# A change to a kernel

A Trainium2 kernel in raw Bass. Each change is traced through the code before it is run; then its result is given, and at the end why.

## The inputs

The reference program's inputs, by name, type and shape:

~~~text
L0_attn_x: float32 [2, 1024, 256]
L0_attn_Wq: float32 [256, 256]
L0_attn_Wk: float32 [256, 256]
L0_attn_Wv: float32 [256, 256]
L0_attn_Wo: float32 [256, 256]
L0_ffn_router_w: float32 [256, 16]
L0_ffn_W1: float32 [16, 256, 512]
L0_ffn_W2: float32 [16, 512, 256]
L1_attn_Wq_down: float32 [256, 48]
L1_attn_q_norm_w: float32 [48]
L1_attn_Wq_up: float32 [48, 2048]
L1_attn_Wq_rope: float32 [256, 1024]
L1_attn_Wkv_down: float32 [256, 64]
L1_attn_kv_norm_w: float32 [64]
L1_attn_Wk_up: float32 [64, 2048]
L1_attn_Wv_up: float32 [64, 2048]
L1_attn_Wk_rope: float32 [256, 1024]
L1_attn_Wout: float32 [2048, 256]
L1_ffn_base_w: float32 [256, 256]
L1_ffn_base_b: float32 [256]
L1_ffn_router_w: float32 [8, 256]
L1_ffn_router_b: float32 [8]
L1_ffn_lora_A: float32 [8, 256, 16]
L1_ffn_lora_B: float32 [8, 16, 256]
~~~

## The kernel

This version passes the check below. Parts that the changes do not touch are left out, as marked.

~~~python
from contextlib import ExitStack
import numpy as np
import concourse.bass as bass
from concourse import mybir
F32 = mybir.dt.float32
F32R = mybir.dt.float32r
I32 = mybir.dt.int32
U32 = mybir.dt.uint32
ALU = mybir.AluOpType
ACT = mybir.ActivationFunctionType
AX_X = mybir.AxisListType.X
AX_XY = mybir.AxisListType.XY
P = 128
BATCH, SEQ, D = 2, 1024, 256
NT = BATCH * SEQ // P
TB = SEQ // P
KD = D // P
# ... lines 18 to 20 left out
NTILE = 48
assert NTILE >= NT * TOP + NE - 1 and NTILE % 2 == 0
ROWS = NT * P + P
NB4 = 4
H0, DH0 = 16, 16
HG = 4
# ... lines 27 to 34 left out
LE, LR = 8, 16
# ... lines 36 to 38 left out
C_ID, C_ONE, C_TRI, C_LOW, C_IOTA, C_TILE = 0, 128, 256, 384, 512, 528
C_EPS = C_TILE + NTILE + 2
# ... lines 41 to 43 left out
class Sem:
    def __init__(self, handle, each, rep, pool_dma):
        self.handle, self.base = handle, each * rep + (0 if pool_dma else 1)
    def at(self, n):
        return self.base + n
def bcast(ap, axis, n):
    ap = ap.unsqueeze(axis)
    shape = list(ap.shape)
    shape[axis] = n
    return ap.to_broadcast(shape)
class Core:
    def __init__(self, nc, ctx):
        self.nc, self.ctx = nc, ctx
        self.handles = {}
        self.fresh = []
    def sb(self, ctx, name, shape, dt=F32):
        return ctx.enter_context(self.nc.sbuf_tensor(name, shape, dt))
    def sem(self, name, each=0, rep=0, pool_dma=False):
        if name not in self.handles:
            self.handles[name] = self.ctx.enter_context(self.nc.semaphore(name))
            if not pool_dma:
                self.fresh.append(self.handles[name])
        return Sem(self.handles[name], each, rep, pool_dma)
    def credit(self, sp):
        for handle in self.fresh:
# ... lines 69 to 85 stand in the diff
    s_in = g.sem("x_moved", 16, 0)
    s_c = g.sem("loaded_constants")
    s_z = g.sem("zeros_made")
    s_zd = g.sem("zero_tile_stored")
    with nc.Block() as block:
        @block.sync
        def _(sp):
            g.credit(sp)
            sp.dma_start(g.X[:, :, :], dram["x"].rearrange("(t p) d -> p t d", p=P)).then_inc(s_in.handle, 16)
            sp.dma_start(g.C[:, :], dram["const"]).then_inc(s_c.handle, 16)
# ... lines 96 to 98 left out
            sp.wait_ge(s_c.handle, s_c.at(16))
        @block.vector
        def _(dve):
            dve.memset(g.Z[:, :], 0.0).then_inc(s_z.handle, 1)
# ... lines 103 to 108 stand in the diff
    s_rw = S("loaded_router", 16)
    s_mv, s_sd, s_rs = norm_sems(g, 2 * rep)
    s_xn, s_xtp, s_xtc = S("xn_tile", NT), S("xnT_in_psum", NT), S("xnT_copied", NT)
    s_lgp, s_lgc = S("logits_in_psum", NT), S("logits_copied", NB4)
# ... lines 113 to 116 left out
    s_pos, s_ei, s_ri, s_po = S("slots", NB4), S("tile_experts", 1), S("tile_rows", 1), S("out_rows", 1)
    s_tz, s_zt = S("tail_rows", 1), S("tails_zeroed", 16 * NE)
    s_sc = S("rows_scattered", 32 * NT, pool_dma=True)
    s_xs = [S(f"slots_loaded{u}", 16 * (NTILE // 2 + 1)) for u in range(2)]
    s_tap, s_tac = S("slotsT_in_psum", NTILE + 2), S("slotsT_copied", NTILE + 2)
    s_h, s_hs = S("hidden_in_psum", NTILE), S("hidden", NTILE)
# ... lines 123 to 131 stand in the diff
        sb = lambda name, shape, dt=F32: g.sb(ctx, f"moe{rep}_{name}", shape, dt)
        W2 = sb("W2", [P, NE, KF, D])
        RW = sb("RW", [P, KD, NE])
        XT = sb("XT", [P, BT, KD, P])
# ... lines 136 to 142 left out
        MS = sb("MS", [P, NB4 + 1, NE])
        BASE = sb("BASE", [P, NE])
# ... lines 145 to 151 stand in the diff
        TP = sb("TP", [P, 2, NE // 2 + NE])
        TZF, TZ = sb("TZF", [1, NE]), sb("TZ", [1, NE], I32)
        CM = sb("CM", [1, NTILE + 2, NE])
        EF, EC, ES, R1, R2, R3 = (sb(n, [1, NTILE + 2]) for n in ("EF", "EC", "ES", "R1", "R2", "R3"))
        EI, RI = (sb(n, [1, NTILE + 2], I32) for n in ("EI", "RI"))
# ... lines 157 to 170 stand in the diff
            with engine.Fori(first, end) as e:
                row = engine.value_load(TZ[0:1, bass.ds(e, 1)], min_val=0, max_val=NE * ROWS - P)
                engine.dma_start(g.XG[bass.ds(row, P), :], g.Z[:, :]).then_inc(s_zt.handle, 16)
        with nc.Block() as block:
            @block.sync
            def _(sp):
                g.credit(sp)
                sp.dma_start(RW[:, :, :], dram["router_w"]).then_inc(s_rw.handle, 16)
# ... lines 179 to 196 left out
            def _(dve):
# ... lines 198 to 280 left out
                for u in range(2):
                    dve.wait_ge(s_tap.handle, s_tap.at(u + 1))
                    dve.tensor_copy(ST[:, u], bank(u)[:, 0:KD * P].rearrange("p (k s) -> p k s", s=P)).then_inc(s_tac.handle, 1)
                with dve.Fori(0, NTILE // 2) as i:
# ... lines 285 to 287 left out
                        dve.tensor_copy(HT[:, u], bank(4 + u)[:, :].rearrange("p (k s) -> p k s", s=P)).then_inc(s_thc.handle, 1)
                    for u in range(2):
# ... lines 290 to 309 stand in the diff
                for t in range(NT):
                    act.wait_ge(s_xtp.handle, s_xtp.at(t + 1))
# ... lines 312 to 335 left out
            def _(pe):
                ident = g.C[:, C_ID:C_ID + P]
                tri, one = g.C[:, C_TRI:C_TRI + P], g.C[:, C_ONE:C_ONE + P]
# ... lines 339 to 412 left out
            def _(pool):
                for t in range(NT):
                    if t % BT == 0:
                        pool.wait_ge(s_pos.handle, s_pos.at(t // BT + 1))
                        pool.wait_ge(s_xn.handle, s_xn.at(t + BT))
# ... lines 418 to 432 stand in the diff
    s_mv, s_sd, s_rs = norm_sems(g, 1)
    s_xn, s_xtp, s_xtc, s_vp, s_vc = S("xn_tile"), S("xnT_in_psum"), S("xnT_copied"), S("values_in_psum"), S("values_copied")
    s_suf, s_lp, s_lc = S("later_tiles"), S("later_in_psum"), S("later_copied")
    s_pj, s_hi, s_lo, s_rows = S("qk_in_psum"), S("high_parts"), S("low_parts"), S("rows_placed")
    s_sh, s_mx, s_mb, s_mt, s_nm, s_e0 = S("rough_scores"), S("piece_max"), S("block_max"), S("maxT_in_psum"), S("max_rows"), S("later_weight")
    s_st, s_p, s_cut, s_v = S("scores"), S("probs"), S("later_keys_cut"), S("values_added")
    s_oc, s_bt, s_f1, s_f2, s_rc, s_ao = S("outT_copied"), S("out_in_psum"), S("later_part"), S("out_sum"), S("out_denominator"), S("out_rows")
    s_atp, s_atc, s_wo, s_x = S("outrowsT_in_psum"), S("outrowsT_copied"), S("projected"), S("x_updated")
    NG = BATCH * NG0
    HB = SEQ // 2
# ... lines 443 to 459 left out
    NPC0 = sum(1 for p in pieces if p[0] == 0)
# ... lines 461 to 464 left out
    begin = {s: sum(per_slot[a] for a in ordered[:n]) for n, s in enumerate(ordered)}
    def pieces_at(G, s):
        if s not in per_slot:
            return G, []
        H = G + 1 if s >= FROM else G
# ... lines 470 to 484 left out
        if (G, s) in ((0, 0), (0, 1)):
            return 1, s
        return (G + 2, (18, 20).index(s)) if s in (18, 20) and G + 2 < NG else None
    with ExitStack() as ctx:
        sb = lambda name, shape, dt=F32: g.sb(ctx, "att_" + name, shape, dt)
        WQK, WV, WO = sb("Wqk", [P, KD, NG0, P]), sb("Wv", [P, KD, D]), sb("Wo", [P, KD, D])
        XNS, XT = sb("XNS", [P, 2, D]), sb("XT", [P, KD, BATCH * SEQ])
        VV, VS, LV = sb("VV", [P, NT, H0 * VW]), sb("VS", [P, TB - 2, D]), sb("LV", [P, TB, D])
        QT, KT = sb("QT", [P, 2, HG, SEQ], F32R), sb("KT", [P, 2, 2, SEQ], F32R)
        SH, SL = sb("SH", [P, SEQ]), sb("SL", [P, SEQ])
        PT, OT = sb("PT", [P, 2, HG, HB]), sb("OT", [P, HB])
        AO, AT = sb("AO", [P, TB, D]), sb("AT", [P, 2, KD, P])
        F1, F2 = sb("F1", [P, 4, HG, DH0]), sb("F2", [P, 4, HG, DH0])
# ... lines 498 to 503 stand in the diff
        one = g.C[:, C_ONE:C_ONE + P]
# ... lines 505 to 518 left out
        with nc.Block() as block:
            @block.sync
            def _(sp):
                g.credit(sp)
# ... lines 523 to 532 stand in the diff
                        sp.wait_ge(s_made.handle, s_made.at(2 * (G + 1)))
                        for e in range(2):
                            for dst, at, row in rows:
                                to, made = 64 * e + row, at + 2 * DH0 * e
                                part = slice(e, HG, 2) if dst is QT else slice(0, 2)
                                sp.dma_start(f32(dst[to:to + DH0, G % 2, part, :]), src[made:made + 2 * DH0, :]).then_inc(s_rows.handle, 16)
                sp.wait_ge(s_w.handle, s_w.at(48))
            @block.gpsimd
# ... lines 541 to 550 stand in the diff
                        pool.wait_ge(s_lp.handle, s_lp.at(TB * b))
                    for n, i in enumerate(range(TB - 3, -1, -1)):
# ... lines 553 to 555 left out
                        pool.tensor_tensor(heads(VS[:, i, :], DH0), after, dense(TB * b + i + 1), ALU.add).then_inc(s_suf.handle, 1)
# ... lines 557 to 568 left out
                def later_parts(G, q):
# ... lines 570 to 576 left out
                    pool.tensor_tensor(F1[:, :, :, :], lv_rows(G // NG0, q)[:, :, hs].rearrange("p t (h d) -> p t h d", d=DH0), bcast(e0, 3, DH0), ALU.mult).then_inc(s_f1.handle, 1)
                    pool.tensor_tensor(D1[:, :, :], e0, bcast(g.C[:, C_CNT + 4 * q:C_CNT + 4 * q + 4], 2, HG), ALU.mult).then_inc(s_f1.handle, 1)
                def out_rows(G, q):
                    n = 2 * G + q
                    hs = slice(G % NG0 * HG * DH0, (G % NG0 + 1) * HG * DH0)
# ... lines 582 to 588 stand in the diff
                    for s in range(NSL):
# ... lines 590 to 606 left out
            def _(pe):
# ... lines 608 to 639 left out
                def rough_scores(H, ns):
                    for n in ns:
                        q, t, _, k0, w, hs = pieces[n]
                        if n == 0:
                            pe.wait_ge(s_rows.handle, s_rows.at(NROW * (H + 1)))
                        if n in (0, NPC0) and H >= 2:
                            pe.wait_ge(s_zero.handle, s_zero.at(4 * (H - 2) + (2 if n == 0 else 4)))
                        if NPC * H + n >= 2:
                            pe.wait_ge(s_mx.handle, s_mx.at(NPC * H + n - 1))
                        i = 4 * q + t
                        out = bank(n % 2)[:, 0:len(hs) * w].rearrange("p (h k) -> p h k", k=w)
                        for m, h in enumerate(hs):
                            ins = pe.matmul(out[:, m, :], QT[:, H % 2, h, i * P:(i + 1) * P], KT[:, H % 2, h // 2, k0:k0 + w], start=(m == 0),
                                            stop=(m == len(hs) - 1))
                        ins.then_inc(s_sh.handle, 1)
                def max_rows(G, q):
                    n = 2 * G + q
                    misc(s_nm, 4 * (n + 1))
                    pe.wait_ge(s_mb.handle, s_mb.at(n + 1))
                    for t in range(4):
                        ins = pe.transpose(MISC[:, t * P:(t + 1) * P], MB[:, t:t + P], ident)
                    ins.then_inc(s_mt.handle, 1)
# ... lines 662 to 673 left out
                def values_of(G, kk):
                    q, j = key_of(kk)
                    if j >= 4 * q:
                        pe.wait_ge(s_cut.handle, s_cut.at(NCUT * G + cuts(2 * kk + 2)))
# ... lines 678 to 684 stand in the diff
                    tile, last = TB * (G // NG0) + j, 4 * q + 3
                    for h in range(HG):
                        hv = (G % NG0 * HG + h) * VW
                        ins = pe.matmul(bank(6)[h * VW:(h + 1) * VW, c0:HB], VV[:, tile, hv:hv + VW], PT[:, kk % 2, h, c0:HB], start=(j == 0), stop=(j == last))
# ... lines 689 to 723 left out
                pe.wait_ge(s_w.handle, s_w.at(48))
# ... lines 725 to 730 left out
                for t in range(TB):
                    if t >= 2:
# ... lines 733 to 746 stand in the diff
                        scores_of(G, s)
                        if s == 6:
                            max_rows(G, 1)
                        if s == 17 and G + 1 < NG:
                            max_rows(G + 1, 0)
# ... lines 752 to 767 left out
                for i in range(TB + 1):
# ... lines 769 to 773 left out
                    if i:
                        if i >= 3:
                            pe.wait_ge(s_x.handle, s_x.at(t - 2))
                        out_projection(t - 1, bank((i - 1) % 2))
# ... lines 778 to 785 stand in the diff
                def values_copy(t, src):
                    act.wait_ge(s_vp.handle, s_vp.at(t + 1))
                    act.copy(dense(t), heads(src[:, 0:D], DH0)).then_inc(s_vc.handle, 1)
                def later_copy(t, src):
                    act.wait_ge(s_lp.handle, s_lp.at(t + 1))
                    act.copy(lv_tile(t), src[:, 0:D]).then_inc(s_lc.handle, 1)
# ... lines 792 to 827 left out
                def fill(what, i):
                    if what == "rows":
                        xt_copy(TB + i, MISC)
                    elif what == "values":
                        values_copy(TB + i, MISC)
                    elif what == "later":
                        later_copy(TB + i, MISC)
# ... lines 835 to 855 stand in the diff
                        if s == 1 and G:
                            out_copy(G - 1, 1)
# ... lines 858 to 870 left out
                for i in range(TB):
                    outrows_copy(TB + i, bank(4 + i % 2))
# ... lines 873 to 888 stand in the diff
                    dve.tensor_tensor(r32(SL[:, part]), src[:, :], SH[:, part], ALU.subtract).then_inc(s_lo.handle, 1)
                def maxima(H, ns):
# ... lines 891 to 923 left out
                def sums(G, q):
# ... lines 925 to 930 left out
                    dve.tensor_tensor(F2[:, :, :, :], u[:, :, :, 0:DH0], F1[:, :, :, :], ALU.add).then_inc(s_f2.handle, 1)
                    dve.tensor_tensor(D2[:, :, :], u[:, :, :, DH0], D1[:, :, :], ALU.add).then_inc(s_f2.handle, 1)
                    dve.wait_ge(s_f2.handle, s_f2.at(2 * n + 2))
                    dve.reciprocal(RC[:, :, :], D2[:, :, :]).then_inc(s_rc.handle, 1)
                def updated(t, src):
                    dve.wait_ge(s_wo.handle, s_wo.at(t + 1))
                    xt = g.X[:, t, :]
# ... lines 938 to 947 stand in the diff
                maxima(0, range(NPC0, begin[0]))
# ... lines 949 to 972 left out
def lora_stage(nc, g, dram, rep, ahead=None):
    S = lambda name, each: g.sem("lora_" + name, each, rep)
    s_w = S("weights", 64)
    s_mv, s_sd, s_rs = norm_sems(g, 3 + 2 * rep)
    s_xn, s_xtp, s_xtc = S("xn_tile", NT), S("xnT_in_psum", NT), S("xnT_copied", NT)
    s_pr, s_mid, s_hb, s_bias = S("mids_in_psum", NT), S("mids_copied", NT), S("half_bias", 1), S("bias_added", NT)
    s_step, s_max, s_idx, s_e = S("routing_step", LORA_STEPS), S("top_probs", NT), S("top_experts", NT), S("exps", 2)
    s_gm, s_mtp, s_mtc, s_lo, s_x = S("gated", NT), S("midsT_in_psum", NT), S("midsT_copied", NT), S("outputs", NT), S("x_updated", NT)
    NL = LE * LR + LE
    NR = 4
    HT = NT // 2
    with ExitStack() as ctx:
        sb = lambda name, shape, dt=F32: g.sb(ctx, f"lora{rep}_{name}", shape, dt)
        WB, WL, BL, BI = sb("Wbase", [P, KD, D]), sb("Wlora", [P, KD, NL]), sb("B", [P, D]), sb("biases", [P, D + LE])
        XN, XT, HB = sb("XN", [P, NR, D]), sb("XT", [P, NT, KD, P]), sb("HB", [P, D])
        ML, LG = sb("ML", [P, NT, NL]), sb("LG", [P, NT, LE])
        MX, SH, EX, SM, RC, PB = sb("MX", [P, NT]), sb("SH", [P, NT, LE]), sb("EX", [P, NT, LE]), sb("SM", [P, NT]), sb("RC", [P, NT]), sb("PB", [P, NT, LE])
# ... lines 990 to 995 stand in the diff
            @block.sync
            def _(sp):
                g.credit(sp)
                sp.dma_start(WL[:, :, :], dram["Wlora"]).then_inc(s_w.handle, 16)
                sp.dma_start(WB[:, :, :], dram["Wbase"]).then_inc(s_w.handle, 16)
                sp.dma_start(BL[:, :], dram["Blora"]).then_inc(s_w.handle, 16)
                sp.dma_start(BI[:, :], dram["biases"].to_broadcast([P, D + LE])).then_inc(s_w.handle, 16)
                if ahead:
# ... lines 1004 to 1007 left out
                    sp.dma_start(ahead.RO[:, :, :], dram["rope"]).then_inc(ahead.s_w.handle, 16)
                    sp.dma_start(ahead.WP[:, :], dram["Wrope"][:, 0:KD * 2 * P]).then_inc(ahead.s_wp.handle, 16)
                    sp.wait_ge(ahead.s_w.handle, ahead.s_w.at(48))
                    sp.wait_ge(ahead.s_w2.handle, ahead.s_w2.at(64))
                    sp.wait_ge(ahead.s_wp.handle, ahead.s_wp.at(16))
                sp.wait_ge(s_w.handle, s_w.at(64))
            @block.gpsimd
            def _(pool):
# ... lines 1016 to 1021 stand in the diff
                    pool.tensor_tensor(g.X[:, t, :], g.X[:, t, :], HB[:, :], ALU.add).then_inc(s_bias.handle, 1)
                if ahead:
                    pool.wait_ge(ahead.s_abc.handle, ahead.s_abc.at(7))
                    pool.tensor_tensor(ahead.WDL[:, :, :], ahead.WD[:, :, :], ahead.WDH[:, :, :].bitcast(F32), ALU.subtract).then_inc(ahead.s_wdl.handle, 1)
                    pool.wait_ge(ahead.s_wh.handle, ahead.s_wh.at(2))
                    pool.tensor_tensor(ahead.WL[:, :], ahead.WP[:, :], ahead.WH[:, :].bitcast(F32), ALU.subtract).then_inc(ahead.s_wl.handle, 1)
                    pool.tensor_tensor(ahead.GL[:, :], ahead.GK[:, 0:P], ahead.GH[:, :].bitcast(F32), ALU.subtract).then_inc(ahead.s_wl.handle, 1)
            @block.tensor
            def _(pe):
# ... lines 1031 to 1080 left out
                for t in range(NT):
# ... lines 1082 to 1084 left out
                    pe.matmul(bank(4 + t % NR)[:, 0:D], MT[:, t % NR, :], BL[:, :], start=False, stop=True).then_inc(s_lo.handle, 1)
                    if t and t + NR - 1 < NT:
# ... lines 1087 to 1094 stand in the diff
                def mids_copy(t):
# ... lines 1096 to 1101 stand in the diff
                        mids_copy(t - 1)
                    if t == HT + 2:
# ... lines 1104 to 1115 left out
                if ahead:
# ... lines 1117 to 1121 left out
                    act.copy(ahead.GH[:, :], ahead.GK[:, 0:P]).then_inc(ahead.s_wh.handle, 1)
                for t in range(NT):
                    act.wait_ge(s_mtp.handle, s_mtp.at(t + 1))
                    if t >= NR:
                        act.wait_ge(s_lo.handle, s_lo.at(t - NR + 1))
# ... lines 1127 to 1141 stand in the diff
                    ins.then_inc(s_step.handle, 1)
                    dve.wait_ge(s_step.handle, s_step.at(n[0]))
                def routed(h):
                    ts = slice(h * HT, (h + 1) * HT)
                    dve.wait_ge(s_mid.handle, s_mid.at((h + 1) * HT))
                    then_wait(dve.tensor_tensor(LG[:, ts, :], ML[:, ts, LE * LR:NL], bcast(BI[:, D:D + LE], 1, HT), ALU.add))
                    then_wait(dve.tensor_reduce(MX[:, ts], LG[:, ts, :], AX_X, ALU.max))
                    then_wait(dve.tensor_tensor(SH[:, ts, :], LG[:, ts, :], bcast(MX[:, ts], 2, LE), ALU.subtract))
# ... lines 1150 to 1170 left out
                def gated(t):
# ... lines 1172 to 1174 left out
                    dve.tensor_tensor(GM[:, t % NR, :].rearrange("p (e r) -> p e r", r=LR), mid, bcast(GT[:, t, :], 2, LR), ALU.mult).then_inc(s_gm.handle, 1)
                def updated(t):
                    dve.wait_ge(s_lo.handle, s_lo.at(t + 1))
                    dve.wait_ge(s_bias.handle, s_bias.at(t + 1))
                    dve.scalar_tensor_tensor(g.X[:, t, :], bank(4 + t % NR)[:, 0:D], 0.5, g.X[:, t, :], ALU.mult, ALU.add).then_inc(s_x.handle, 1)
                def partial_stats(t):
                    if rep == 0:
# ... lines 1182 to 1187 stand in the diff
                assert n[0] == LORA_STEPS, n[0]
                for t in range(NT):
                    updated(t)
                    if t + NR < NT:
# ... lines 1192 to 1195 left out
class LatentWeights:
    def __init__(self, nc, g, ctx, up):
        S = lambda name: g.sem("mla_" + name)
        self.s_w, self.s_w2, self.s_gk = S("weights"), S("up_weights"), S("key_map_zeroed")
        self.s_abp, self.s_abc, self.s_wdl = S("absorbed_in_psum"), S("absorbed_copied"), S("down_low")
        self.s_wp, self.s_wh, self.s_wl = S("pair_weights"), S("pair_weights_high"), S("pair_weights_low")
        sb = lambda name, shape, dt=F32: g.sb(ctx, "mla_" + name, shape, dt)
        self.WN = sb("norms", [P, NLAT])
        self.WDH, self.WDL = sb("WdownH", [P, KD, NLAT], F32R), sb("WdownL", [P, KD, NLAT], F32R)
        self.RO = sb("rope", [P, 2, SEQ])
        self.GK, self.UV = sb("GK", [DKVL, (NP1 + 1) * P]), sb("UV", [P, NP1, D])
        self.WP = sb("Wpair", [P, KD * 2 * P])
        self.WH, self.WL = sb("WpairH", [P, KD * 2 * P], F32R), sb("WpairL", [P, KD * 2 * P], F32R)
        self.GH, self.GL = sb("GH", [DKVL, P], F32R), sb("GL", [DKVL, P], F32R)
        self.WQT, self.WKT, self.WVT = (g.sb(up, "mla_" + n, [P, H1, m]) for n, m in (("WqT", DQL), ("WkT", DKVL), ("WvT", DKVL)))
        self.WOU, self.WD = g.sb(up, "mla_Wout", [P, H1, D]), g.sb(up, "mla_Wdown", [P, KD, NLAT])
def mla_stage(nc, g, dram, up):
    S = lambda name: g.sem("mla_" + name)
    s_fill, s_made = S("rows_filled"), S("filled")
    s_mv, s_sd, s_rs = norm_sems(g, 4)
    s_xn, s_xtp, s_xth, s_xtl = S("xn_tile"), S("xnT_in_psum"), S("xnT_high"), S("xnT_low")
# ... lines 1217 to 1222 left out
    s_sh, s_mx, s_mb, s_mt, s_nm = S("rough_scores"), S("piece_max"), S("block_max"), S("maxT_in_psum"), S("max_rows")
    s_st, s_p, s_v, s_ps = S("scores"), S("probs"), S("values_added"), S("probs_summed")
    s_oc, s_dn, s_rc, s_la = S("out_copied"), S("denominators"), S("reciprocal_denominators"), S("latent_out")
    s_o, s_x = S("outputs"), S("x_updated")
    NL = DQL + DKVL
    NS = 2 * TB
    HB = SEQ // 2
# ... lines 1230 to 1232 left out
    A, B, C = 0, 1, 7
# ... lines 1234 to 1249 left out
    with ExitStack() as ctx:
        sb = lambda name, shape, dt=F32: g.sb(ctx, "mla_" + name, shape, dt)
        WN, WDH, WDL, RO = up.WN, up.WDH, up.WDL, up.RO
        GK, UV, WP, WH, WL, GH, GL = up.GK, up.UV, up.WP, up.WH, up.WL, up.GH, up.GL
        bank, banks = g.bank, g.banks
        ident = g.C[:, C_ID:C_ID + P]
        one = g.C[:, C_ONE:C_ONE + DKVL]
# ... lines 1257 to 1262 left out
        SH, SL = sb("SH", [P, 3, HB]), sb("SL", [P, 3, HB])
# ... lines 1264 to 1267 left out
        XNS = SL[:, 0, :].rearrange("p (u d) -> p u d", u=2)
# ... lines 1269 to 1282 left out
        with nc.Block() as block:
            @block.sync
            def _(sp):
                g.credit(sp)
                rows = lambda dst: f32(dst[0:1, :, :, :]).rearrange("p u h s -> p (u h s)")
# ... lines 1288 to 1334 left out
            def _(pool):
# ... lines 1336 to 1341 left out
                for b in range(BATCH):
                    weights_low(b * NP1 + 1, 1)
                    def sums(it, q, between=None):
# ... lines 1345 to 1411 left out
                    def rough_scores(it, buf, ns):
                        for n in ns:
                            q, (t, h, c) = n // NPC, PIECES[n % NPC]
                            if n == 0:
                                pe.wait_ge(s_kr.handle, s_kr.at(256 * (it + 1)))
                                pe.wait_ge(s_kl.handle, s_kl.at(128 * (it + 1)))
                            if n == NLATE:
                                pe.wait_ge(s_la.handle, s_la.at(2 * it))
                            elif n > 1:
                                pe.wait_ge(s_mx.handle, s_mx.at(2 * NPC * it + (n if n > NLATE else n - 1)))
                            tile = 4 * q + t
                            pe.matmul(bank(piece_bank(n))[:, :], QH[USED, buf, h, tile * P:(tile + 1) * P], KH[USED, buf, h, c * HB:(c + 1) * HB],
                                      start=True, stop=True).then_inc(s_sh.handle, 1)
                    def max_rows(it, q):
                        blk = 2 * it + q
                        pe.wait_ge(s_mb.handle, s_mb.at(blk + 1))
                        for t in range(4):
                            ins = pe.transpose(bank(A)[:, t * P:(t + 1) * P], MB[:, t:t + P], ident)
                        ins.then_inc(s_mt.handle, 1)
# ... lines 1431 to 1667 left out
            def _(dve):
# ... lines 1669 to 1671 left out
                for b in range(BATCH):
# ... lines 1673 to 1726 left out
                    def reciprocals(blk, parts):
# ... lines 1728 to 1830 left out
def store_stage(nc, g, out):
    s_out = g.sem("x_moved", 16, 1)
    with nc.Block() as block:
        @block.sync
        def _(sp):
# ... lines 1836 to 1838 left out
def macaron_program(nc, dram, out, stages="mamlLl"):
    with ExitStack() as ctx:
        g = Core(nc, ctx)
        g.X = g.sb(ctx, "X", [P, NT, D])
        g.C = g.sb(ctx, "C", [P, C_END])
        g.ST = g.sb(ctx, "ST", [P, NT, 6])
        g.MV = g.sb(ctx, "MV", [P, NT, 2])
        g.SD = g.sb(ctx, "SD", [P, NT])
        g.Z = g.sb(ctx, "Z", [P, D])
        g.RS = g.sb(ctx, "RS", [P, NT])
        g.XG = nc.dram_tensor("slots_in", [NE * ROWS + P, D], F32, kind="Internal").ap()
        g.YG = nc.dram_tensor("slots_out", [NTILE * P, D], F32, kind="Internal").ap()
# ... lines 1851 to 1857 stand in the diff
                g.W1 = g.sb(moe, f"W1_{rep}", [P, NE, KD, FF])
                if rep == 0:
                    load_stage(nc, g, dram)
                moe_stage(nc, g, dram, rep)
        experts(0)
        if "a" in stages:
            attention_stage(nc, g, dram)
        if stages.count("m") > 1:
            experts(1)
        with ExitStack() as held:
            with ExitStack() as up:
                latent = LatentWeights(nc, g, held, up)
                lora_stage(nc, g, dram, 0, latent)
            mla_stage(nc, g, dram, latent)
# ... lines 1872 to 1918 left out
def kernel(**inputs):
# ... lines 1920 to 1922 left out
    arrays, dram = {}, {}
    for name, a in lay_out({k: np.asarray(v) for k, v in inputs.items()}).items():
        arrays[f"in_{name}_dram"] = a
        dram[name] = nc.dram_tensor(f"in_{name}_dram", a.shape, F32, kind="ExternalInput").ap()
# ... lines 1927 to 1930 left out
~~~

## The check

Each version is built for the chip and then run in the instruction-level simulator with its race detector on. The run must end, and the outputs must be finite and agree with the reference within bounds. A version can fail by a data race, a semaphore race, a deadlock, NaN or inf, wrong values, a read of memory that it has not written, or a refusal by the build. The simulator fills memory that was never written with NaN and refuses most reads of bytes that still belong to an earlier tile.

## Change 1, to the kernel above

~~~diff
--- before.py
+++ after.py
@@ -69,17 +69,26 @@
             sp.sem_inc(handle, 1)
         self.fresh = []
 def norm_sems(g, turn):
-    return (g.sem("norm_" + n, each, turn) for n, each in (("stats", NT), ("deviations", 1), ("reciprocals", 1)))
+    return (g.sem("norm_" + n, each, turn) for n, each in (("stats", NT), ("deviations", NB4), ("reciprocals", NB4)))
 def norm_stats_dve(dve, g, s_mv):
     for t in range(NT):
         dve.bn_aggr(g.MV[:, t, :], g.ST[:, t, :]).then_inc(s_mv.handle, 1)
 def norm_sd_act(act, g, s_mv, s_sd):
     act.wait_ge(s_mv.handle, s_mv.at(NT))
-    act.activation(g.SD[:, :], g.MV[:, :, 1], ACT.Sqrt, bias=g.C[:, C_EPS:C_EPS + 1]).then_inc(s_sd.handle, 1)
+    act.activation(g.SD[:, :], g.MV[:, :, 1], ACT.Sqrt, bias=g.C[:, C_EPS:C_EPS + 1]).then_inc(s_sd.handle, NB4)
 def norm_rs_dve(dve, g, s_sd, s_rs):
-    dve.wait_ge(s_sd.handle, s_sd.at(1))
-    dve.reciprocal(g.RS[:, :], g.SD[:, :]).then_inc(s_rs.handle, 1)
-    dve.wait_ge(s_rs.handle, s_rs.at(1))
+    dve.wait_ge(s_sd.handle, s_sd.at(NB4))
+    dve.reciprocal(g.RS[:, :], g.SD[:, :]).then_inc(s_rs.handle, NB4)
+    dve.wait_ge(s_rs.handle, s_rs.at(NB4))
+def part_sd_act(act, g, s_mv, s_sd, n):
+    tiles = slice(n * NT // NB4, (n + 1) * NT // NB4)
+    act.wait_ge(s_mv.handle, s_mv.at((n + 1) * NT // NB4))
+    act.activation(g.SD[:, tiles], g.MV[:, tiles, 1], ACT.Sqrt, bias=g.C[:, C_EPS:C_EPS + 1]).then_inc(s_sd.handle, 1)
+def part_rs_dve(dve, g, s_sd, s_rs, n):
+    tiles = slice(n * NT // NB4, (n + 1) * NT // NB4)
+    dve.wait_ge(s_sd.handle, s_sd.at(n + 1))
+    dve.reciprocal(g.RS[:, tiles], g.SD[:, tiles]).then_inc(s_rs.handle, 1)
+    dve.wait_ge(s_rs.handle, s_rs.at(n + 1))
 def normalize(dve, g, out, t):
     return dve.tensor_scalar(out, g.X[:, t, :], g.MV[:, t, 0:1], g.RS[:, bass.ds(t, 1)], ALU.subtract, ALU.mult)
 def load_stage(nc, g, dram):
@@ -103,6 +112,44 @@
             dve.wait_ge(s_in.handle, s_in.at(16))
             with dve.Fori(0, NT) as t:
                 dve.bn_stats(g.ST[:, t, :], g.X[:, t, :])
+class ExpertSums:
+    NQ = 8
+    PER = NT // NQ
+    def __init__(self, g, rep):
+        S = lambda name, each, **kind: g.sem("moe_" + name, each, rep, **kind)
+        self.g = g
+        self.s_po, self.s_yd = S("out_rows", 1), S("expert_out_stored", 16 * NTILE)
+        self.s_ga = [S(f"rows_gathered{q}", 32 * self.PER, pool_dma=True) for q in range(self.NQ)]
+        self.s_first, self.s_second, self.s_stats = S("first_added", NT), S("second_added", NT), S("row_stats", NT)
+        self.rep = rep
+    def buffers(self, ctx):
+        self.Y1, self.Y2 = (self.g.sb(ctx, f"sums{self.rep}_{n}", [P, tiles, D]) for n, tiles in (("Y1", NT), ("Y2", NT // 2)))
+        return self
+    def gather(self, pool, tiles):
+        g, s_second = self.g, self.s_second
+        pool.wait_ge(self.s_po.handle, self.s_po.at(1))
+        pool.wait_ge(self.s_yd.handle, self.s_yd.at(16 * NTILE))
+        for t in tiles:
+            if t >= NT // 2:
+                pool.wait_ge(s_second.handle, s_second.at(t - NT // 2 + 1))
+            s_ga = self.s_ga[t // self.PER]
+            pool.indirect_dma_start(self.Y1[:, t, :], None, g.YG, bass.IndirectOffsetOnAxis(g.PO[:, 0, t:t + 1], 0)).then_inc(s_ga.handle, 16)
+            pool.indirect_dma_start(self.Y2[:, t % (NT // 2), :], None, g.YG, bass.IndirectOffsetOnAxis(g.PO[:, 1, t:t + 1], 0)).then_inc(s_ga.handle, 16)
+    def add(self, dve, q, s_mv):
+        g = self.g
+        tiles = range(q * self.PER, (q + 1) * self.PER)
+        dve.wait_ge(self.s_ga[q].handle, self.s_ga[q].at(32 * self.PER))
+        for t in tiles:
+            dve.scalar_tensor_tensor(g.X[:, t, :], self.Y1[:, t, :], g.GH[:, 0, t:t + 1], g.X[:, t, :], ALU.mult, ALU.add).then_inc(self.s_first.handle, 1)
+        for t in tiles:
+            dve.wait_ge(self.s_first.handle, self.s_first.at(t + 1))
+            dve.scalar_tensor_tensor(g.X[:, t, :], self.Y2[:, t % (NT // 2), :], g.GH[:, 1, t:t + 1], g.X[:, t, :], ALU.mult, ALU.add).then_inc(self.s_second.handle, 1)
+        for t in tiles:
+            dve.wait_ge(self.s_second.handle, self.s_second.at(t + 1))
+            dve.bn_stats(g.ST[:, t, :], g.X[:, t, :]).then_inc(self.s_stats.handle, 1)
+        for t in tiles:
+            dve.wait_ge(self.s_stats.handle, self.s_stats.at(t + 1))
+            dve.bn_aggr(g.MV[:, t, :], g.ST[:, t, :]).then_inc(s_mv.handle, 1)
 def moe_stage(nc, g, dram, rep):
     S = lambda name, each, **kind: g.sem("moe_" + name, each, rep, **kind)
     s_w1, s_w2 = S("loaded_W1", 64), S("loaded_W2", 64)
@@ -123,9 +170,7 @@
     s_thp, s_thc = S("hiddenT_in_psum", NTILE), S("hiddenT_copied", NTILE)
     s_y, s_yc = S("expert_out_in_psum", NTILE), S("expert_out_copied", NTILE)
     s_yd = S("expert_out_stored", 16 * NTILE)
-    NQ = 8
-    s_ga = [S(f"rows_gathered{q}", 32 * NT // NQ, pool_dma=True) for q in range(NQ)]
-    s_add = S("first_added", NT)
+    g.sums = ExpertSums(g, rep)
     BT = NT // NB4
     AHEAD = 2
     with ExitStack() as ctx:
@@ -145,7 +190,7 @@
         SL = sb("SL", [P, NT, NE])
         PT = sb("PT", [P, 2, NT, NE])
         PF = sb("PF", [P, 2, NT])
-        PI, PO = sb("PI", [P, 2, NT], I32), sb("PO", [P, 2, NT], I32)
+        PI, PO, GH = sb("PI", [P, 2, NT], I32), g.PO, g.GH
         NI = sb("NI", [P, NE], I32)
         NI2 = sb("NI2", [P, NE], I32)
         TE = sb("TE", [P, NE])
@@ -157,14 +202,12 @@
         GP = sb("GP", [P, NT])
         GE = sb("GE", [P, NT])
         GS = sb("GS", [P, NT])
-        GH = sb("GH", [P, 2, NT])
         GR = sb("GR", [P, NT])
         XS = sb("XS", [P, 2, D])
         ST = sb("ST", [P, 2, KD, P])
         HS = sb("HS", [P, 2, FF])
         HT = sb("HT", [P, 2, KF, P])
         YS = sb("YS", [P, 2, D])
-        Y2 = sb("Y2", [P, 8, D])
         bank = g.bank
         def zero_tails(engine, first, end):
             engine.wait_ge(s_tz.handle, s_tz.at(1))
@@ -290,20 +333,6 @@
                         dve.wait_ge(s_tap.handle, s_tap.at(2 * i + u + 3))
                         dve.wait_ge(s_h.handle, s_h.at(2 * i + u + 1))
                         dve.tensor_copy(ST[:, u], bank(u)[:, 0:KD * P].rearrange("p (k s) -> p k s", s=P)).then_inc(s_tac.handle, 1)
-                per = NT // NQ
-                for q in range(NQ):
-                    dve.wait_ge(s_ga[q].handle, s_ga[q].at(32 * per))
-                    with dve.Fori(q * per, (q + 1) * per) as t:
-                        dve.scalar_tensor_tensor(g.X[:, t, :], g.XN[:, t, :], GH[:, 0, bass.ds(t, 1)], g.X[:, t, :],
-                                                 ALU.mult, ALU.add).then_inc(s_add.handle, 1)
-                    with dve.Fori(q * per, (q + 1) * per) as t:
-                        dve.wait_ge(s_add.handle, s_add.at(t + 1))
-                        ins = dve.scalar_tensor_tensor(g.X[:, t, :], Y2[:, t - q * per // 8 * 8, :], GH[:, 1, bass.ds(t, 1)],
-                                                       g.X[:, t, :], ALU.mult, ALU.add)
-                        ins.then_inc(g.s_second[rep].handle, 1)
-                    with dve.Fori(q * per, (q + 1) * per) as t:
-                        dve.wait_ge(g.s_second[rep].handle, g.s_second[rep].at(t + 1))
-                        dve.bn_stats(g.ST[:, t, :], g.X[:, t, :])
             @block.scalar
             def _(act):
                 norm_sd_act(act, g, s_mv, s_sd)
@@ -418,15 +447,6 @@
                     for k in range(2):
                         pool.indirect_dma_start(g.XG, bass.IndirectOffsetOnAxis(PI[:, k, t:t + 1], 0),
                                                 g.XN[:, t, :], None).then_inc(s_sc.handle, 16)
-                pool.wait_ge(s_po.handle, s_po.at(1))
-                pool.wait_ge(s_yd.handle, s_yd.at(16 * NTILE))
-                per = NT // NQ
-                for t in range(NT):
-                    if t >= NT // 2:
-                        pool.wait_ge(g.s_second[rep].handle, g.s_second[rep].at(t - NT // 2 + 1))
-                    q = t // per
-                    pool.indirect_dma_start(g.XN[:, t, :], None, g.YG, bass.IndirectOffsetOnAxis(PO[:, 0, t:t + 1], 0)).then_inc(s_ga[q].handle, 16)
-                    pool.indirect_dma_start(Y2[:, t % 8, :], None, g.YG, bass.IndirectOffsetOnAxis(PO[:, 1, t:t + 1], 0)).then_inc(s_ga[q].handle, 16)
 def attention_stage(nc, g, dram):
     S = lambda name, **kind: g.sem("att_" + name, **kind)
     s_w, s_fill, s_afill, s_c, s_zero = S("weights"), S("filled"), S("filled_by_act"), S("masks"), S("max_rows_cleared")
@@ -498,6 +518,7 @@
         D1, D2, RC = sb("D1", [P, 4, HG]), sb("D2", [P, 4, HG]), sb("RC", [P, 4, HG])
         MX, MB, E0 = sb("MX", [P, 2, 2, HG, 4]), sb("MB", [P, P + 4]), sb("E0", [P, 2, HG, 4])
         SEEN = sb("SEEN", [P, HB])
+        expert = g.sums.buffers(ctx)
         SLOW = sb("SLOW", [P, P])
         bank, banks = g.bank, g.banks
         ident = g.C[:, C_ID:C_ID + P]
@@ -523,10 +544,8 @@
                 sp.dma_start(WQK[:, :, :, :], dram["Wqk"]).then_inc(s_w.handle, 16)
                 sp.dma_start(WV[:, :, :], dram["Wv"]).then_inc(s_w.handle, 16)
                 sp.dma_start(WO[:, :, :], dram["Wo"]).then_inc(s_w.handle, 16)
-                sp.wait_ge(s_fill.handle, s_fill.at(3))
+                sp.wait_ge(s_afill.handle, s_afill.at(4))
                 for G in range(NG):
-                    if G == 1:
-                        sp.wait_ge(s_afill.handle, s_afill.at(2))
                     if G >= 2:
                         sp.wait_ge(s_st.handle, s_st.at(NSL * (G - 1)))
                     for src, s_made, rows in ((SH, s_hi, ((QT, 0, 0), (KT, 64, 0), (QT, 0, 16), (KT, 64, 33))), (SL, s_lo, ((KT, 64, 16), (QT, 0, 33)))):
@@ -541,10 +560,7 @@
             def _(pool):
                 pool.wait_ge(s_x.handle, s_x.at(0))
                 pool.memset(MB[:, :], 0.0).then_inc(s_fill.handle, 1)
-                pool.wait_ge(s_xn.handle, s_xn.at(TB))
-                pool.wait_ge(s_fill.handle, s_fill.at(1))
-                pool.memset(f32(QT[:, 0, :, :]), 0.0).then_inc(s_fill.handle, 1)
-                pool.memset(f32(KT[:, 0, :, :]), -1.0).then_inc(s_fill.handle, 1)
+                expert.gather(pool, range(NT))
                 def later_tiles(b):
                     pool.wait_ge(s_vc.handle, s_vc.at(TB * (b + 1)))
                     if b:
@@ -582,7 +598,7 @@
                     pool.wait_ge(s_rc.handle, s_rc.at(n + 1))
                     pool.wait_ge(s_f2.handle, s_f2.at(2 * n + 2))
                     pool.tensor_tensor(ao_rows(G // NG0, q)[:, :, hs].rearrange("p t (h d) -> p t h d", d=DH0), F2[:, :, :, :], bcast(RC[:, :, :], 3, DH0), ALU.mult).then_inc(s_ao.handle, 1)
-                pool.wait_ge(s_rs.handle, s_rs.at(1))
+                pool.wait_ge(s_rs.handle, s_rs.at(NB4))
                 later_tiles(0)
                 t = TB
                 for G in range(NG):
@@ -678,7 +694,7 @@
                     else:
                         pe.wait_ge(s_p.handle, s_p.at(NSL * G + 2 * kk + 2))
                     if G == 0 and kk == 0:
-                        pe.wait_ge(s_afill.handle, s_afill.at(4))
+                        pe.wait_ge(s_afill.handle, s_afill.at(6))
                     if j == 0:
                         pe.wait_ge(s_oc.handle, s_oc.at(2 * G + q))
                     c0 = columns(q, j)
@@ -733,14 +749,16 @@
                         pe.wait_ge(s_vc.handle, s_vc.at(t - 1))
                     values(t, bank(2 + t % 2))
                 pe.wait_ge(s_c.handle, s_c.at(3))
+                rough_scores(0, range(NPC0))
+                max_rows(0, 0)
+                rough_scores(0, range(NPC0, begin[0]))
                 for t in range(TB):
                     if t >= 2:
                         pe.wait_ge(s_lc.handle, s_lc.at(t - 1))
+                    elif t == 1:
+                        pe.wait_ge(s_nm.handle, s_nm.at(4))
                     later_values(t, bank(6 + t % 2))
                 free[0] = (s_lc, TB)
-                rough_scores(0, range(NPC0))
-                max_rows(0, 0)
-                rough_scores(0, range(NPC0, begin[0]))
                 for G in range(NG):
                     for s in range(NSL):
                         H, todo = pieces_at(G, s)
@@ -778,8 +796,6 @@
             @block.scalar
             def _(act):
                 act.wait_ge(s_x.handle, s_x.at(0))
-                norm_sd_act(act, g, s_mv, s_sd)
-                nc.scalar.preload_act_table(ACT.Exp)
                 def xt_copy(t, src):
                     act.wait_ge(s_xtp.handle, s_xtp.at(t + 1))
                     act.copy(XT[:, :, t * P:(t + 1) * P], src[:, 0:KD * P].rearrange("p (k s) -> p k s", s=P)).then_inc(s_xtc.handle, 1)
@@ -835,21 +851,26 @@
                     elif what == "outT":
                         outrows_copy(i, MISC)
                 ones = lambda n: bcast(one, 1, n)
+                for u in range(2):
+                    act.activation(QT[:, u, :, :].rearrange("p h (n c) -> p (h n) c", c=P), ones(HG * TB), ACT.Copy, scale=0.0).then_inc(s_afill.handle, 1)
+                    act.activation(KT[:, u, :, :].rearrange("p h (n c) -> p (h n) c", c=P), ones(2 * TB), ACT.Copy, scale=-1.0).then_inc(s_afill.handle, 1)
                 for half in range(2):
+                    part_sd_act(act, g, s_mv, s_sd, half)
                     for t in range(4 * half, 4 * half + 4):
                         xt_copy(t, bank(t % 2))
                     high(0, half, bank(4 + half))
-                act.activation(QT[:, 1, :, :].rearrange("p h (n c) -> p (h n) c", c=P), ones(HG * TB), ACT.Copy, scale=0.0).then_inc(s_afill.handle, 1)
-                act.activation(KT[:, 1, :, :].rearrange("p h (n c) -> p (h n) c", c=P), ones(2 * TB), ACT.Copy, scale=-1.0).then_inc(s_afill.handle, 1)
                 for t in range(TB):
                     values_copy(t, bank(2 + t % 2))
-                for t in range(TB):
-                    later_copy(t, bank(6 + t % 2))
+                for n in range(2, NB4):
+                    part_sd_act(act, g, s_mv, s_sd, n)
+                nc.scalar.preload_act_table(ACT.Exp)
                 beside = VV[:, :, :].rearrange("p t (h d) -> p (t h) d", d=VW)
                 act.activation(beside[:, :, DH0 + 1:VW], bcast(one[:, 0:VW - DH0 - 1], 1, NT * H0), ACT.Copy, scale=0.0).then_inc(s_afill.handle, 1)
                 act.activation(beside[:, :, DH0:DH0 + 1], bcast(one[:, 0:1], 1, NT * H0), ACT.Copy, scale=1.0).then_inc(s_afill.handle, 1)
                 max_copies(0, 0)
                 later_weight(0, 0)
+                for t in range(TB):
+                    later_copy(t, bank(6 + t % 2))
                 for G in range(NG):
                     for s in range(NSL):
                         exp_of(G, s)
@@ -873,16 +894,19 @@
             @block.vector
             def _(dve):
                 dve.wait_ge(s_x.handle, s_x.at(0))
-                norm_stats_dve(dve, g, s_mv)
-                norm_rs_dve(dve, g, s_sd, s_rs)
-                for t in range(TB):
-                    if t >= 2:
-                        dve.wait_ge(s_xtp.handle, s_xtp.at(t - 1))
-                    normalize(dve, g, XNS[:, t % 2, :], t).then_inc(s_xn.handle, 1)
-                    if t == 1:
-                        dve.tensor_copy(SEEN[:, 0:3 * P].rearrange("p (n k) -> p n k", k=P), bcast(one, 1, 3)).then_inc(s_c.handle, 1)
-                        dve.tensor_copy(SEEN[:, 3 * P:HB], g.C[:, C_LOW:C_LOW + P]).then_inc(s_c.handle, 1)
-                        dve.tensor_tensor(SLOW[:, :], g.C[:, C_LOW:C_LOW + P], ident, ALU.subtract).then_inc(s_c.handle, 1)
+                dve.tensor_copy(SEEN[:, 0:3 * P].rearrange("p (n k) -> p n k", k=P), bcast(one, 1, 3)).then_inc(s_c.handle, 1)
+                dve.tensor_copy(SEEN[:, 3 * P:HB], g.C[:, C_LOW:C_LOW + P]).then_inc(s_c.handle, 1)
+                dve.tensor_tensor(SLOW[:, :], g.C[:, C_LOW:C_LOW + P], ident, ALU.subtract).then_inc(s_c.handle, 1)
+                def summed(n):
+                    for q in range(2 * n, 2 * n + 2):
+                        expert.add(dve, q, s_mv)
+                for half in range(2):
+                    summed(half)
+                    part_rs_dve(dve, g, s_sd, s_rs, half)
+                    for t in range(4 * half, 4 * half + 4):
+                        if t >= 2:
+                            dve.wait_ge(s_xtp.handle, s_xtp.at(t - 1))
+                        normalize(dve, g, XNS[:, t % 2, :], t).then_inc(s_xn.handle, 1)
                 def low(G, half, src):
                     dve.wait_ge(s_hi.handle, s_hi.at(2 * G + half + 1))
                     part = slice(half * HB, (half + 1) * HB)
@@ -938,10 +962,15 @@
                     dve.tensor_tensor(xt, src[:, 0:D], xt, ALU.add).then_inc(s_x.handle, 1)
                     dve.wait_ge(s_x.handle, s_x.at(t + 1))
                     dve.bn_stats(g.ST[:, t, :], xt)
-                dve.wait_ge(s_c.handle, s_c.at(3))
-                dve.wait_ge(s_fill.handle, s_fill.at(3))
+                summed(2)
                 low(0, 0, bank(4))
                 low(0, 1, bank(5))
+                summed(3)
+                for n in range(2, NB4):
+                    part_rs_dve(dve, g, s_sd, s_rs, n)
+                dve.wait_ge(s_c.handle, s_c.at(3))
+                dve.wait_ge(s_fill.handle, s_fill.at(1))
+                dve.wait_ge(s_afill.handle, s_afill.at(4))
                 maxima(0, range(NPC0))
                 block_max(0, 0)
                 max_copies(0, 0)
@@ -990,6 +1019,7 @@
         M8, I8, IF = sb("M8", [P, NT, 8]), sb("I8", [P, NT, 8], U32), sb("IF", [P, NT, 8])
         OH, G1, G2, TS, TR, GT = sb("OH", [P, 2, NT, LE]), sb("G1", [P, NT, LE]), sb("G2", [P, NT, LE]), sb("TS", [P, NT]), sb("TR", [P, NT]), sb("GT", [P, NT, LE])
         GM, MT = sb("GM", [P, NR, LE * LR]), sb("MT", [P, NR, P])
+        sums = g.sums.buffers(ctx) if ahead else None
         bank = g.bank
         ident = g.C[:, C_ID:C_ID + P]
         with nc.Block() as block:
@@ -1016,6 +1046,7 @@
                 if ahead:
                     pool.wait_ge(s_w.handle, s_w.at(0))
                     pool.memset(ahead.GK[:, :], 0.0).then_inc(ahead.s_gk.handle, 1)
+                    sums.gather(pool, range(NT))
                 pool.wait_ge(s_hb.handle, s_hb.at(1))
                 for t in range(NT):
                     pool.wait_ge(s_xn.handle, s_xn.at(t + 1))
@@ -1087,8 +1118,9 @@
                         base(t + NR - 1)
             @block.scalar
             def _(act):
-                norm_sd_act(act, g, s_mv, s_sd)
-                nc.scalar.preload_act_table(ACT.Exp)
+                if not sums:
+                    norm_sd_act(act, g, s_mv, s_sd)
+                    nc.scalar.preload_act_table(ACT.Exp)
                 def exps(h):
                     act.wait_ge(s_step.handle, s_step.at(h * LORA_STEPS // 2 + 3))
                     act.activation(EX[:, h * HT:(h + 1) * HT, :], SH[:, h * HT:(h + 1) * HT, :], ACT.Exp).then_inc(s_e.handle, 1)
@@ -1096,6 +1128,8 @@
                     act.wait_ge(s_pr.handle, s_pr.at(t + 1))
                     act.copy(ML[:, t, :], bank(2 + t % 2)[:, 0:NL]).then_inc(s_mid.handle, 1)
                 for t in range(NT):
+                    if sums and t % NR == 0:
+                        part_sd_act(act, g, s_mv, s_sd, t // NR)
                     act.wait_ge(s_xtp.handle, s_xtp.at(t + 1))
                     act.copy(XT[:, t], bank(t % 2)[:, 0:KD * P].rearrange("p (k s) -> p k s", s=P)).then_inc(s_xtc.handle, 1)
                     if t:
@@ -1127,15 +1161,25 @@
                     act.copy(MT[:, t % NR, :], bank(t % 2)[:, 0:P]).then_inc(s_mtc.handle, 1)
             @block.vector
             def _(dve):
-                norm_stats_dve(dve, g, s_mv)
-                norm_rs_dve(dve, g, s_sd, s_rs)
-                for t in range(NT):
-                    if t >= NR:
-                        dve.wait_ge(s_xtp.handle, s_xtp.at(t - NR + 1))
-                    normalize(dve, g, XN[:, t % NR, :], t).then_inc(s_xn.handle, 1)
-                    if t == 0:
-                        dve.wait_ge(s_w.handle, s_w.at(64))
-                        dve.tensor_scalar(HB[:, :], BI[:, 0:D], 0.5, None, ALU.mult).then_inc(s_hb.handle, 1)
+                if not sums:
+                    norm_stats_dve(dve, g, s_mv)
+                    norm_rs_dve(dve, g, s_sd, s_rs)
+                def rows(m):
+                    if sums:
+                        for q in range(2 * m, 2 * m + 2):
+                            sums.add(dve, q, s_mv)
+                        part_rs_dve(dve, g, s_sd, s_rs, m)
+                    for t in range(NR * m, NR * (m + 1)):
+                        if t >= NR:
+                            dve.wait_ge(s_xtp.handle, s_xtp.at(t - NR + 1))
+                        normalize(dve, g, XN[:, t % NR, :], t).then_inc(s_xn.handle, 1)
+                if sums:
+                    dve.wait_ge(s_x.handle, s_x.at(0))
+                rows(0)
+                dve.wait_ge(s_w.handle, s_w.at(64))
+                dve.tensor_scalar(HB[:, :], BI[:, 0:D], 0.5, None, ALU.mult).then_inc(s_hb.handle, 1)
+                for m in range(1, 3 if sums else 4):
+                    rows(m)
                 n = [0]
                 def then_wait(ins):
                     n[0] += 1
@@ -1182,6 +1226,8 @@
                         dve.wait_ge(s_x.handle, s_x.at(t + 1))
                         dve.bn_stats(g.ST[:, t, :], g.X[:, t, :])
                 routed(0)
+                if sums:
+                    rows(3)
                 for t in range(NR):
                     gated(t)
                 routed(1)
@@ -1851,7 +1897,7 @@
         PS = ctx.enter_context(nc.psum_tensor("PS", [P, 8, 512], F32))
         g.bank = lambda n: PS[:, n, :]
         g.banks = lambda n, m: PS[:, n:n + m, :].rearrange("p b c -> p (b c)")
-        g.s_second = [g.sem(f"second_added{r}") for r in range(2)]
+        g.PO, g.GH = g.sb(ctx, "PO", [P, 2, NT], I32), g.sb(ctx, "GH", [P, 2, NT])
         def experts(rep):
             with ExitStack() as moe:
                 g.XN = g.sb(moe, f"XN{rep}", [P, NT, D])
~~~

### Trace

**Step 1. The hunks in order.**
1. `norm_sems`: deviations and reciprocals go from 1 to `NB4`=4 counts per turn; whole-array helpers increment by 4; `part_sd_act` and `part_rs_dve` handle 4 tiles each.
2. New `ExpertSums`: semaphores, Y1 (16 tiles), Y2 (8 tiles), gather on Pool, add on Vector.
3. `moe_stage`: gather, add, local PO, GH and Y2 leave.
4. Attention: buffers added; QT/KT fills move to Scalar; `s_fill` shrinks to 1, `s_afill` grows to 6; rough scores precede `later_values`; Vector start rebuilt.
5. LoRA: the same sums when `ahead`; `rows(m)` replaces the loop.
6. `macaron_program`: `g.PO`, `g.GH` global; `g.s_second` gone.

**Step 2. Norm counts over the turns.**
Turn order is moe 0, attention 1, moe 2, lora 3, mla 4, lora 5. Base is `4 * turn + 1`. Whole-array turns add 4 in one increment. Split turns add 1 four times. Attention runs n=0,1 in the halves loop and n=2,3 afterwards; lora runs `t // NR` = 0..3. Each turn adds exactly 4, so the bases agree. An unseen wait left at `at(1)` in a whole-array turn would still pass only at the jump to 4.

**Step 3. Gather and add counts.**
PER=2, so each `s_ga[q]` receives 2 tiles × 2 DMAs × 16 = 64, equal to `32 * self.PER`. Only the full 64 is awaited, which meets the DMA page's warning that intermediate counts prove nothing. Rep 1 starts at 64, and `pool_dma` semaphores carry no credit, so the base is 64.
Does Pool block for ever? Tiles 0..7 have no slot wait. Tile 8 waits for second 1, tile 15 for second 8. Vector adds q=0..3 from tiles 0..7 alone, giving second 8. Y2 slot t-8 is therefore read before its overwrite. `first_added`, `second_added` and `row_stats` each count 16 per rep. Every in-place update of X, then ST, then MV, has its own completion wait, as the Trainium skill's VectorE page requires for same-engine read after write.

**Step 4. Who writes what is gathered.**
PO is written in moe as `g.PO` (the alias `PO, GH = g.PO, g.GH`), and Pool waits `s_po` and all `s_yd` before reading YG. GH was produced in the moe block; the next moe rewrites it only after attention's adds.

**Step 5. Does removing the Pool wait from moe expose YS?**
The final stores read YS; the removed `s_yd` wait formerly sat at the end of moe. Sync lines 179 to 196 are left out, so whether Sync still waits there is not visible. By size, YS lies far into the moe area (after XN, about 128 KiB of W1 and W2, and roughly 31 KiB more). In attention that offset falls around Y1, at about 165 to 181 KB above the globals, and its gathers wait for `s_yd`. The lora overlap cannot be formed. This stays a residual risk, not a finding.

**Step 6. Attention space.**
With VW=32 and NG0=4, printed attention tiles come to 165456 bytes; Y1 and Y2 add 24576, making 190032. Globals without C are 16384+384+128+64+1024+64+128+128 = 18304. Sum: 208336. The usable limit is about 208 KiB, which leaves about 4,500 for C. C reaches a little past index 578, about 2400 bytes, and `C_END` is not printed. It appears to fit by about 2 KB.

**Step 7. Fills.**
Scalar writes QT/KT for u=0,1: afill 1..4. Sync waits 4 before placing rows, so row DMAs cannot precede the fills. VV's columns are afill 5 and 6, and `values_of` waits 6. `s_fill` now reaches 1; the Vector wait is `at(1)`. The old `at(3)` waits printed are both removed. The new u=0 operands have the same form as u=1: out `[P, 32, 128]` for QT and `[P, 16, 128]` for KT, from C's ones broadcast to 32 and 16, and C is loaded in the first block.

**Step 8. Attention start, traced for a cycle.**
Vector: summed(0) gives mv 4; Scalar part 0 gives sd 1; Vector rs 1; tiles 0..3. Scalar copies tiles 0..3, then `high(0, 0)`, then part 1, which needs mv 8 from summed(1), already free of PE waits. TensorE lines 725 to 730 are left out; with halves matching Scalar's loop this moves. Then values: PE fills, Scalar copies 8, part 2 needs mv 12. Vector reaches summed(2) directly, then `low` waits `s_hi`, given by Scalar before values_copy. summed(3) gives mv 16, and part_rs 2 and 3 follow Scalar. Pool passes `s_rs.at(4)` afterwards. No cycle.

**Step 9. Rough scores moved ahead of later values.**
`rough_scores(0)` needs rows (high and low), present. From n=2 it needs `s_mx`, given by Vector maxima after part_rs. `max_rows(0,0)` writes MISC; Scalar and Vector copies give `s_nm`. Later tile 0 uses bank 6; tile 1 uses bank 7 and waits `s_nm.at(4)`, which protects MISC if it is bank 7. Scalar now runs `max_copies` before `later_copy`, matching PE's order; the opposite order would have locked.
`free[0] = (s_lc, TB)` now follows `max_rows`, so misc uses its unseen initial value; PE sends nothing to MISC earlier in the printed lines.
Is bank 6 still guarded for `values_of(0,0)`? It follows `s_cut` or `s_p`, which depend on Scalar's exps, queued after all later copies; ScalarE is strict FIFO by the PSUM page. Closed.

**Step 10. LoRA.**
rows(0) has no PE wait; HB then comes from s_w 64, releasing Pool's bias. rows(1) normalizes behind `s_xtp`. Scalar at t=4 asks mv 8, which Vector gives before it needs Scalar. rows(2) gives tiles 8..11. routed(0) needs mids 8, copied at t=8, and exps(0) at `t == HT + 2` = 10, both before Scalar stops at t=12 for mv 16. After routed(0), rows(3) releases it. Pool's gathers end at second 8, given in rows(1), before its bias loop. The bias on X follows `s_xn`, so the sums and stats are finished. Rep 1 passes `ahead=None` and keeps the whole-array path with all four `rows`.

**Step 11. Weighing.**
No printed line fails. Remaining risks are the unseen misc start, the unseen Sync tail in moe, and space. The riskiest new access is later tile 1 into bank 7 after `max_rows`, closed by `pe.wait_ge(s_nm.handle, s_nm.at(4))`. The forecast is a pass; a data race would be the next likeliest.

Verdict before the run: it passes the check (chance of passing: 70 in 100).

### Result

The version passed the check. It also gave the right result on a Trainium2 chip.

## Why change 1 passed

A near version failed with a semaphore race:

~~~text
SemaphoreRace: DVE (I-5095) waits for semaphore $187 moe_first_added >= 2, which can be met by SP (I-1114) (incremented it to 1), DVE (I-5092) (incremented it to 2) and also by DVE (I-5092) (incremented it to 2), DVE (I-5093) (incremented it to 3): on hardware the wait may pass after either.
~~~

From that version to this one (the hunks that bear on the fault; 4 others are left out):

~~~diff
--- before.py
+++ after.py
@@ -116,5 +116,5 @@
     NQ = 8
     PER = NT // NQ
-    def __init__(self, g, ctx, rep):
+    def __init__(self, g, rep):
         S = lambda name, each, **kind: g.sem("moe_" + name, each, rep, **kind)
         self.g = g
@@ -122,5 +122,8 @@
         self.s_ga = [S(f"rows_gathered{q}", 32 * self.PER, pool_dma=True) for q in range(self.NQ)]
         self.s_first, self.s_second, self.s_stats = S("first_added", NT), S("second_added", NT), S("row_stats", NT)
-        self.Y1, self.Y2 = g.sb(ctx, f"sums{rep}_Y1", [P, NT, D]), g.sb(ctx, f"sums{rep}_Y2", [P, NT // 2, D])
+        self.rep = rep
+    def buffers(self, ctx):
+        self.Y1, self.Y2 = (self.g.sb(ctx, f"sums{self.rep}_{n}", [P, tiles, D]) for n, tiles in (("Y1", NT), ("Y2", NT // 2)))
+        return self
     def gather(self, pool, tiles):
         g, s_second = self.g, self.s_second
@@ -168,4 +171,5 @@
     s_y, s_yc = S("expert_out_in_psum", NTILE), S("expert_out_copied", NTILE)
     s_yd = S("expert_out_stored", 16 * NTILE)
+    g.sums = ExpertSums(g, rep)
     BT = NT // NB4
     AHEAD = 2
@@ -515,5 +519,5 @@
         MX, MB, E0 = sb("MX", [P, 2, 2, HG, 4]), sb("MB", [P, P + 4]), sb("E0", [P, 2, HG, 4])
         SEEN = sb("SEEN", [P, HB])
-        expert = ExpertSums(g, ctx, rep)
+        expert = g.sums.buffers(ctx)
         SLOW = sb("SLOW", [P, P])
         bank, banks = g.bank, g.banks
~~~

The weak point is the starting credit of the non-Pool semaphores. `sem` puts a new handle in `fresh`, and `g.credit(sp)` in the next block raises it to 1, the base from which `at(n)` counts. `g.sums = ExpertSums(g, rep)` now stands in `moe_stage`, so `first_added`, `second_added` and `row_stats` are credited by that stage's SP, a block before attention's Vector engine first increments them.

The near version first created them with `expert = ExpertSums(g, ctx, rep)` inside attention. Their credit then ran in the same block as the adds. Vector's opening `dve.wait_ge(s_x.handle, s_x.at(0))` proves that `s_x` was credited; `s_x` was created earlier, and the later credits could still be outstanding. The first wait, `at(1)` = 2, could be met by the credit plus the first add (I-1114, I-5092) or by two adds (I-5092, I-5093). On hardware the wait may pass after either, as the message says, so the count of 2 no longer has one meaning. The deciding rule comes from the code's credit scheme and the message. Splitting off `buffers(ctx)` lets the semaphores be made early while Y1 and Y2 still live in the attention or LoRA memory. The LoRA wait on `s_x.at(0)` is a separate line; no run shows what its absence alone would do.

The trace in hindsight. The pass was forecast without examining the credit order: Step 3 counts `first_added` to 16 but does not ask which block's SP supplies its base of 1, and Step 10 passes over LoRA's new `s_x.at(0)` wait. Step 8 is false at "already free of PE waits": before summed(1), Vector normalizes tiles 2 and 3 behind `s_xtp.at(1)` and `s_xtp.at(2)`, which TensorE gives; there is still no cycle. The space sum recounts to 208336 bytes, leaving about 4,500 for C. Steps 5, 8, 9 and 10 lean partly on left-out lines: Sync's tail, TensorE's start, `misc` and `exps(0)`. The pass settles the doubts about space, Sync's tail and the start of `misc` for the checked run.

To carry over. When a helper that creates credited semaphores moves between stages, find the block whose `g.credit(sp)` initializes each one and check that something orders that credit before the wait, or before every increment by another engine that a wait on the semaphore does not count, unless that increment is ordered after the wait; a wait for `at(0)` on an earlier credited semaphore does not cover later ones.
